# A change to a kernel

A Trainium2 kernel in raw Bass. Each change is traced through the code before it is run; then its result is given, and at the end why.

## The inputs

From the reference program:

~~~python
kernel_name = 'mk_adj_preln_d2_adj_512_ff51d0'
_drawn_inputs = setup_inputs
def setup_inputs(seed: int = 0):
    np.random.seed(seed)
    _w = jnp.asarray
    def _rec_inputs():
        import jax
        import jax.numpy as jnp
        _gk = jax.random.key(seed)
        x = -0.000125 + 0.9999 * jax.random.normal(jax.random.fold_in(_gk, 1), (16, 1024, 512), jnp.float32)
        _a = jax.random.bernoulli(jax.random.fold_in(_gk, 2), 0.03125, (1024, 1024))
        _af = _a.astype(jnp.float32)
        adj = _af
        return x, adj
    x, adj = _rec_inputs()
    def _L0_gnn_setup():
        import jax, jax.numpy as jnp
        import numpy as np
        ALPHA = 0.2
        key = jax.random.key(seed)
        k0, k1, k2, k3 = jax.random.split(key, 4)
        B, N, C, F = (64, 1024, 512, 512)
        x = jax.random.normal(k0, (B, N, C), dtype=jnp.float32)
        W = jax.random.normal(k1, (C, F), dtype=jnp.float32) * (1.414 / np.sqrt(C + F))
        a = jax.random.normal(k2, (2 * F, 1), dtype=jnp.float32) * (1.414 / np.sqrt(2 * F + 1))
        beta = jnp.ones((1,), dtype=jnp.float32)
        mask = (jax.random.uniform(k3, (N, N)) < 0.3).astype(jnp.float32)
        return {'x': x, 'W': W, 'a': a, 'beta': beta, 'mask': mask}
    _L0_gnn_all = _L0_gnn_setup()
    _L0_gnn_in = {k: v for k, v in _L0_gnn_all.items() if k in ('W', 'a', 'beta', )}
    del _L0_gnn_all
    def _L1_gnn_setup():
        import jax, jax.numpy as jnp
        import numpy as np
        B, N, D, O = (8, 4096, 512, 512)
        key = jax.random.key(seed)
        k1, k2, k3, k4 = jax.random.split(key, 4)
        x = jax.random.normal(k1, (B, N, D), dtype=jnp.float32)
        adj = jax.random.uniform(k2, (N, N), dtype=jnp.float32)
        weight = jax.random.normal(k3, (D, O), dtype=jnp.float32) * 0.02
        bias = jax.random.normal(k4, (O,), dtype=jnp.float32) * 0.02
        return {'x': x, 'adj': adj, 'weight': weight, 'bias': bias}
    _L1_gnn_all = _L1_gnn_setup()
    _L1_gnn_in = {k: v for k, v in _L1_gnn_all.items() if k in ('weight', 'bias', )}
    del _L1_gnn_all
    return {
        "x": x,
        "adj": adj,
        "L0_gnn_W": _L0_gnn_in["W"],
        "L0_gnn_a": _L0_gnn_in["a"],
        "L0_gnn_beta": _L0_gnn_in["beta"],
        "L1_gnn_weight": _L1_gnn_in["weight"],
        "L1_gnn_bias": _L1_gnn_in["bias"],
    }
def setup_inputs(seed=0):
    import zlib
    import numpy as np
    out = dict(_drawn_inputs(seed))
    spreads = {}
    factors = {'L0_gnn_a': 8.0, 'L1_gnn_bias': 8.0}
    for name, (base, spread) in spreads.items():
        noise = np.random.default_rng([zlib.crc32(name.encode()), seed]).standard_normal(out[name].shape)
        drawn = base * np.exp(spread * noise) if base else spread * noise
        out[name] = jnp.asarray(drawn.astype(out[name].dtype))
    for name, factor in factors.items():
        out[name] = (out[name] * factor).astype(out[name].dtype)
    return out
~~~

## The kernel

This version passes the check below. Parts that the changes do not touch are left out, as marked.

~~~python
from contextlib import ExitStack
import concourse.bass as bass
from concourse import mybir
F32 = mybir.dt.float32
F16 = mybir.dt.float16
I32 = mybir.dt.int32
ALU = mybir.AluOpType
ACT = mybir.ActivationFunctionType
AX = mybir.AxisListType
ABSMAX = bass.bass_isa.ReduceOp.absmax
P = 128
SLOTS = 32
STAGES = 3
EPS = 1e-5
SLOPE = 0.2
HUGE = 3.0e38
TINY = 1.0e-30
# ... lines 18 to 30 stand in the diff
BLOCKS = [("att", 0, 1), ("y", 0, 2), ("y", 1, 2), ("out", 0, 2), ("gw", 0, 1), ("att", 1, 1), ("out", 1, 2), ("gw", 1, 1)]
def tile_at(times, time):
    return times.index(time) if time in times else None
def tiles_at(times, time):
    return [n for n, t in enumerate(times) if t == time]
class Batch:
    def __init__(self, pair, offset):
        self.pair, self.offset = pair, offset
        self.number = 2 * pair + offset
        self.parity = offset % 2
    def count(self, per_batch, done):
# ... lines 42 to 47 stand in the diff
def two_layers(nc, x, adj, W, a, beta, weight, bias, out):
    B, N, C = x.shape
    T = N // P
    K = C // P
    HALF = N // 2
    TH = T // 2
# ... lines 54 to 64 stand in the diff
        for r in (B, B + 1):
            iteration(edge(r), edge(r - 1))
    with ExitStack() as ctx:
        def sb(name, shape, dt):
            return ctx.enter_context(nc.sbuf_tensor(name, shape, dt))
        def sem(name):
            return ctx.enter_context(nc.semaphore(name))
        ident = sb("ident", [P, P], F32)
# ... lines 73 to 78 stand in the diff
        pow2 = sb("pow2", [P, 5], F32)
        inv2 = sb("inv2", [P, 5], F32)
        scale = sb("scale", [P, 7], F32)
        w_scale, w2_scale, adj_scale, p_scale, g_scale, z_scale, o_scale = (scale[:, k:k + 1] for k in range(7))
        inexact = sb("inexact", [P, 1], I32)
        v_cols = sb("v_cols", [P, 2 * K], F32)
        v_rows = sb("v_rows", [P, 2, C], F32)
        bias_rows = sb("bias_rows", [P, C], F32)
        w_hi = sb("w_hi", [P, K, C], F16)
        w_lo = sb("w_lo", [P, K, C], F16)
        w2_hi = sb("w2_hi", [P, K, C], F16)
        w2_lo = sb("w2_lo", [P, K, C], F16)
        adjT_hi = sb("adjT_hi", [P, T, N], F16)
        adjT_lo = sb("adjT_lo", [P, T, N], F16)
# ... lines 93 to 105 left out
        adj_in = sb("adj_in", [P, 2, N], F32)
        probs = sb("probs", [P, 2, N], F32)
# ... lines 108 to 113 left out
        rows_hi = sb("rows_hi", [P, 2, N], F16)
        rows_lo = sb("rows_lo", [P, 2, N], F16)
        PT = sb("PT", [P, 2, T, N], F16)
        PT_hi, PT_lo = PT[:, 0], PT[:, 1]
        gT_hi = sb("gT_hi", [P, K, HALF], F16)
        gT_lo = sb("gT_lo", [P, K, HALF], F16)
        elu = sb("elu", [P, 2, C], F32)
        x1 = sb("x1", [P, T, C], F32)
        stats1 = sb("stats1", [P, T, 6], F32)
        mean1 = sb("mean1", [P, T, 2], F32)
        var1 = sb("var1", [P, T], F32)
        rstd1 = sb("rstd1", [P, T], F32)
        shift1 = sb("shift1", [P, T], F32)
        h1 = sb("h1", [P, 2, C], F32)
        h1_hi = sb("h1_hi", [P, T, C], F16)
# ... lines 129 to 139 stand in the diff
        w2_loaded = sem("w2_loaded")
# ... lines 141 to 159 stand in the diff
        x_reloaded = [sem(f"x_reloaded{k}") for k in range(T)]
        stored = [sem(f"stored{k}") for k in range(T)]
        stats0_taken = sem("stats0_taken")
        mean0_ready = sem("mean0_ready")
        var0_ready = sem("var0_ready")
        rstd0_ready = sem("rstd0_ready")
        shift0_ready = sem("shift0_ready")
        h0_ready = sem("h0_ready")
# ... lines 168 to 175 left out
        masked_ready = sem("masked_ready")
# ... lines 177 to 203 left out
        yT_hi_ready = sem("yT_hi_ready")
# ... lines 205 to 208 left out
        def wait_apart(eng, *waits):
            waits = [(sem, value if isinstance(value, int) else eng.to_reg(value)) for sem, value in waits]
            eng.wait_ge(consts_ready, 4)
            for sem, value in waits:
                at_least(eng, sem, value)
        block = ctx.enter_context(nc.Block())
        @block.sync
        def _(sp):
            sp.dma_start(W_in.rearrange("p (k c) -> p k c", k=K), W.rearrange("(k p) c -> p k c", p=P)).then_inc(w_loaded, 16)
# ... lines 218 to 227 stand in the diff
                for n in tiles_at(OUT, time):
                    sp.wait_ge(result_ready, b.count(T, n + 1))
# ... lines 230 to 237 stand in the diff
                                   (att_done, b.count(T, TH * (n // TH + 1) - T)))
                    for rows, turned in ((rows_hi, PT_hi), (rows_lo, PT_lo)):
                        sp.dma_start_transpose(turned[:, :, n * P:(n + 1) * P], rows[:, n % 2, :])\
                            .then_inc(rows_turned[n % 2], 16)
                for n in tiles_at(LOAD_X, time):
                    at_least(sp, h0_ready, b.count(T, n + 1 - 4))
# ... lines 244 to 256 stand in the diff
        @block.gpsimd
        def _(pool):
            pool.memset(ident[:, :], 0.0).then_inc(consts_ready, 1)
            pool.memset(ones[:, :], 1.0).then_inc(consts_ready, 1)
            pool.memset(minus_half[:, :], -0.5).then_inc(consts_ready, 1)
            pool.wait_ge(consts_ready, 1)
            pool.affine_select(out=ident[:, :], in_=ident[:, :], compare_op=ALU.not_equal, fill=1.0, base=0,
                               pattern=[[-1, P]], channel_multiplier=1).then_inc(consts_ready, 1)
            pool.wait_ge(consts_ready, 4)
            pool.wait_ge(v_cols_ready, 2 * K)
# ... lines 267 to 278 stand in the diff
                                   ALU.mult, ALU.add).then_inc(var_sem, 1)
                pool.wait_ge(var_sem, b.count(T, n + 1))
                pool.tensor_tensor(rstd[:, n:n + 1], var[:, n:n + 1], minus_half[:, :], ALU.pow).then_inc(rstd_sem, 1)
                wait_apart(pool, (rstd_sem, b.count(T, n + 1)))
                pool.tensor_scalar(shift[:, n:n + 1], mean[:, n, 0:1], rstd[:, n:n + 1], -1.0,
                                   ALU.mult, ALU.mult).then_inc(shift_sem, 1)
            def step(b, time):
                for n in tiles_at([t + 1 for t in GW], time):
                    norm_scale(b, n, mean1_ready, mean1, var1_ready, var1, rstd1_ready, rstd1, shift1_ready, shift1)
                for n in tiles_at([t + 1 for t in PRE], time):
                    wait_apart(pool, (masked_ready, b.count(T, n + 1)))
                    pool.tensor_scalar(minus_top[:, n:n + 1], top[:, n:n + 1], -1.0, None, ALU.mult)\
                        .then_inc(minus_top_ready, 1)
                for n in tiles_at([t + 2 for t in PRE], time):
                    wait_apart(pool, (exp_ready, b.count(T, n + 1)),
                                     (diag_added, b.count(T, n + 1 - T)))
                    pool.tensor_scalar(beta_denom[:, n:n + 1], denom[:, b.parity, n:n + 1], betas[:, 0:1], None, ALU.mult)\
# ... lines 296 to 302 stand in the diff
                        .then_inc(s2_diag_ready, 1)
                for n in tiles_at([t + 3 for t in GW], time):
                    pool.wait_ge(h1_hi_ready, b.count(T, n + 1))
                    pool.tensor_tensor(h1_lo[:, n, :], h1[:, n % 2, :], h1_hi[:, n, :], ALU.subtract)\
                        .then_inc(h1_lo_ready, 1)
                for n in tiles_at([t + 5 for t in GW], time):
                    pool.tensor_tensor(x1[:, n, :], x1[:, n, :], bias_rows[:, :], ALU.add).then_inc(x1_bias_ready, 1)
                for n in tiles_at([t + 2 for t in LN0], time):
                    pool.wait_ge(h0_hi_ready, b.count(T, n + 1))
                    at_least(pool, att_done, b.count(T, -T))
                    pool.tensor_tensor(h0_lo[:, b.parity, n, :], h0[:, n % 2, :], h0_hi[:, b.parity, n, :], ALU.subtract)\
                        .then_inc(h0_lo_ready, 1)
            def group(b, time):
                for n in tiles_at(GW, time):
# ... lines 317 to 326 stand in the diff
        @block.scalar
# ... lines 328 to 338 stand in the diff
                    at_least(act, rows_turned[n % 2], b.count(128, 32 * (n // 2)))
                    act.activation(rows_hi[:, n % 2, :], probs[:, n % 2, :], ACT.Copy, scale=p_scale)\
                        .then_inc(rows_hi_ready, 1)
                for n in tiles_at([t + 2 for t in PRE], time):
                    act.wait_ge(minus_top_ready, b.count(T, n + 1))
                    act.activation(probs[:, n % 2, :], probs[:, n % 2, :], ACT.Exp, bias=minus_top[:, n:n + 1],
                                   accum_out=denom[:, b.parity, n:n + 1]).then_inc(exp_ready, 1)
                for n in tiles_at([t + 3 for t in GW], time):
                    act.wait_ge(h1_ready, b.count(T, n + 1))
                    act.activation(h1_hi[:, n, :], h1[:, n % 2, :], ACT.Copy).then_inc(h1_hi_ready, 1)
                for n in tiles_at([t + 2 for t in GW], time):
                    act.wait_ge(shift1_ready, b.count(T, n + 1))
                    at_least(act, h1_lo_ready, b.count(T, n + 1 - 2))
                    act.activation(h1[:, n % 2, :], x1[:, n, :], ACT.Relu, bias=shift1[:, n:n + 1],
                                   scale=rstd1[:, n:n + 1]).then_inc(h1_ready, 1)
                for n in tiles_at([t + 2 for t in LN0], time):
                    act.wait_ge(h0_ready, b.count(T, n + 1))
                    at_least(act, att_done, b.count(T, -T))
                    act.activation(h0_hi[:, b.parity, n, :], h0[:, n % 2, :], ACT.Copy).then_inc(h0_hi_ready, 1)
                for n in tiles_at([t + 1 for t in LN0], time):
                    act.wait_ge(shift0_ready, b.count(T, n + 1))
                    at_least(act, h0_lo_ready, b.count(T, n + 1 - 2))
                    at_least(act, s2_ready, b.count(T, n + 1 - 2))
                    act.activation(h0[:, n % 2, :], x_in[:, n % 4, :], ACT.Relu, bias=shift0[:, n:n + 1],
                                   scale=rstd0[:, n:n + 1]).then_inc(h0_ready, 1)
# ... lines 364 to 371 stand in the diff
                for n in tiles_at(ATT, time):
                    half, c = divmod(n, K)
                    act.wait_ge(att_done, b.count(T, n + 1))
                    act.activation(gT_hi[:, c, :], sums[c][:, :], ACT.Copy, scale=g_scale).then_inc(gT_hi_ready, 1)
                for n in tiles_at(GW, time):
                    act.wait_ge(gw_done, b.count(T, n + 1))
                    act.wait_ge(z_rows_ready, b.count(1, 1))
                    at_least(act, x1_ready, b.count(T, n + 1 - 2))
                    act.activation(elu[:, n % 2, :], sums[n % 4][:, :], ACT.Exp, scale=z_rows[:, b.parity, n:n + 1])\
                        .then_inc(elu_exp_ready, 1)
                for n in tiles_at(Y, time):
# ... lines 383 to 393 stand in the diff
        @block.vector
        def _(dve):
            dve.wait_ge(w_loaded, 16)
            dve.wait_ge(a_loaded, 32)
            for k in range(2 * K):
                if k >= 1:
# ... lines 400 to 452 stand in the diff
                    dve.scalar_tensor_tensor(rows_lo[:, n % 2, :], probs[:, n % 2, :], p_scale, rows_hi[:, n % 2, :],
                                             ALU.mult, ALU.subtract).then_inc(rows_lo_ready, 1)
                for n in tiles_at([t + 3 for t in PRE], time):
                    own = probs[:, n % 2, n * P:(n + 1) * P]
                    dve.wait_ge(beta_denom_ready, b.count(T, n + 1))
                    dve.scalar_tensor_tensor(own, ident[:, :], beta_denom[:, n:n + 1], own, ALU.mult, ALU.add)\
                        .then_inc(diag_added, 1)
                if time == RECIP:
                    dve.wait_ge(exp_ready, b.count(T, T))
                    at_least(dve, z_rows_ready, b.count(1, 0))
                    dve.reciprocal(inv_denom[:, :], denom[:, b.parity, :]).then_inc(inv_denom_ready, 1)
                    dve.wait_ge(inv_denom_ready, b.count(1, 1))
                    dve.tensor_scalar(z_rows[:, b.parity, :], inv_denom[:, :], z_scale, None, ALU.mult).then_inc(z_rows_ready, 1)
                for n in tiles_at([t + 1 for t in GW], time):
                    dve.wait_ge(x1_ready, b.count(T, n + 1))
                    dve.bn_stats(stats1[:, n, :], x1[:, n, :]).then_inc(stats1_taken, 1)
                    wait_apart(dve, (stats1_taken, b.count(T, n + 1)))
                    dve.bn_aggr(mean1[:, n, :], stats1[:, n, :]).then_inc(mean1_ready, 1)
                for n in tiles_at([t + 1 for t in PRE], time):
                    own = probs[:, n % 2, :]
                    dve.wait_ge(scores_ready, b.count(T, n + 1))
                    dve.scalar_tensor_tensor(own, own, SLOPE, own, ALU.mult, ALU.max).then_inc(leaky_ready, 1)
                    wait_apart(dve, (leaky_ready, b.count(T, n + 1)),
                                    (adj_loaded[n % 2], b.count(64, 16 * (n // 2 + 1))))
                    dve.tensor_tensor_reduce(own, own, adj_in[:, n % 2, :], 1.0, -HUGE, ALU.mult, ALU.max, top[:, n:n + 1])\
                        .then_inc(masked_ready, 1)
                for n in tiles_at([t + 2 for t in LN0], time):
                    dve.wait_ge(h0_ready, b.count(T, n + 1))
                    at_least(dve, s2_ready, b.count(T, n))
                    dve.tensor_tensor_reduce(junk[:, :], h0[:, n % 2, :], v_rows[:, 0, :], 1.0, 0.0, ALU.mult, ALU.add,
                                             s1[:, b.parity, n:n + 1]).then_inc(s1_ready, 1)
                    dve.wait_ge(s1_ready, b.count(T, n + 1))
                    dve.tensor_tensor_reduce(junk[:, :], h0[:, n % 2, :], v_rows[:, 1, :], 1.0, 0.0, ALU.mult, ALU.add,
                                             s2[:, n:n + 1]).then_inc(s2_ready, 1)
                for n in tiles_at(LN0, time):
# ... lines 488 to 491 left out
            def group(b, time):
                for n in tiles_at(ATT, time):
                    c = n % K
                    dve.wait_ge(gT_hi_ready, b.count(T, n + 1))
                    dve.scalar_tensor_tensor(gT_lo[:, c, :], sums[c][:, :], g_scale, gT_hi[:, c, :], ALU.mult, ALU.subtract)\
                        .then_inc(gT_lo_ready, 1)
                for n in tiles_at(GW, time):
                    own = elu[:, n % 2, :]
                    dve.wait_ge(elu_exp_ready, b.count(T, n + 1))
                    dve.tensor_scalar(own, own, 1.0, -1.0, ALU.min, ALU.add).then_inc(elu_low_ready, 1)
                    dve.wait_ge(elu_low_ready, b.count(T, n + 1))
                    dve.scalar_tensor_tensor(own, sums[n % 4][:, :], z_rows[:, b.parity, n:n + 1], own, ALU.mult, ALU.max)\
                        .then_inc(elu_ready, 1)
# ... lines 505 to 511 stand in the diff
                    dve.wait_ge(out_done, b.count(T, n + 1))
                    dve.wait_ge(x1_bias_ready, b.count(T, n + 1))
                    dve.scalar_tensor_tensor(x1[:, n, :], sums[n % 4][:, :], o_scale, x1[:, n, :], ALU.mult, ALU.add)\
                        .then_inc(result_ready, 1)
            def iteration(batches, _):
# ... lines 517 to 522 stand in the diff
        @block.tensor
# ... lines 524 to 549 stand in the diff
                    present = batches if back <= k else last_batches
                    if stage in present:
                        at_least(pe, emptied[kind], present[stage].count(T, TH * half + i + 1))
                        return
            def products(bank, pairs):
                for j, (stationary, moving) in enumerate(pairs):
                    last = pe.matmul(bank, stationary, moving, start=(j == 0), stop=(j == len(pairs) - 1))
                return last
            def group(b, time, batches, last_batches):
                bank_free((time % SLOTS) // TH, time % TH, batches, last_batches)
                for n in tiles_at(ATT, time):
                    half, c = divmod(n, K)
                    cols, rows = slice(c * P, (c + 1) * P), slice(half * HALF, (half + 1) * HALF)
                    if c == 0:
                        for turned in rows_turned:
                            pe.wait_ge(turned, b.count(128, 64 * (half + 1)))
                        pe.wait_ge(h0_lo_ready, b.count(T, T))
                    products(sums[c][:, :], [
                        pair for j in range(T) for pair in (
                            (h0_hi[:, b.parity, j, cols], PT_hi[:, j, rows]),
                            (h0_hi[:, b.parity, j, cols], PT_lo[:, j, rows]),
                            (h0_lo[:, b.parity, j, cols], PT_hi[:, j, rows]))
# ... lines 572 to 577 stand in the diff
                            (gT_hi[:, c, rows], w_hi[:, c, :]),
                            (gT_hi[:, c, rows], w_lo[:, c, :]),
                            (gT_lo[:, c, rows], w_hi[:, c, :]))
                    ]).then_inc(gw_done, 1)
                for n in tiles_at(Y, time):
                    half, d = divmod(n, K)
                    cols, rows = slice(d * P, (d + 1) * P), slice(half * HALF, (half + 1) * HALF)
                    if n == 0:
# ... lines 586 to 592 stand in the diff
                        pe.matmul(bank, h1_hi[:, j, cols], adjT_hi[:, j, rows], start=False, stop=False)
                    for j in range(T):
                        last = pe.matmul(bank, h1_lo[:, j, cols], adjT_hi[:, j, rows], start=False, stop=(j == T - 1))
                    last.then_inc(y_done, 1)
                for n in tiles_at(OUT, time):
                    rows = slice(n * P, (n + 1) * P)
                    pe.wait_ge(yT_lo_ready, b.count(T, TH * (n // TH + 1)))
                    products(sums[n % 4][:, :], [
                        pair for d in range(K) for pair in (
                            (yT_hi[:, d, rows], w2_hi[:, d, :]),
                            (yT_hi[:, d, rows], w2_lo[:, d, :]),
# ... lines 604 to 613 stand in the diff
                    for stage in batches:
                        time = SLOTS * stage + slot
                        if time in ATT + GW + Y + OUT:
# ... lines 617 to 623 stand in the diff
    import numpy as _np
    import concourse.bacc as _bacc
    from concourse import mybir as _mybir
    from concourse.bass_utils import run_bass_kernel_spmd as _run
    nc = _bacc.Bacc("TRN2", target_bir_lowering=False, num_devices=1, dynamic_dma_scratch_size=1024)
    arrays, args = {}, []
    for name in _INS:
        a = _np.ascontiguousarray(inputs[name])
        arrays[f"in_{name}_dram"] = a
        args.append(nc.dram_tensor(f"in_{name}_dram", a.shape, _mybir.dt.from_np(a.dtype), kind="ExternalInput").ap())
    for i, (shape, dtype) in enumerate(_OUTS):
        dt = _mybir.dt.from_np(_np.dtype(dtype))
        args.append(nc.dram_tensor(f"out_{i}_dram", shape, dt, kind="ExternalOutput").ap())
# ... lines 637 to 639 left out
~~~

## The check

Each version is built for the chip and then run in the instruction-level simulator with its race detector on. The run must end, and the outputs must be finite and agree with the reference within bounds. A version can fail by a data race, a semaphore race, a deadlock, NaN or inf, wrong values, a read of memory that it has not written, or a refusal by the build. The simulator fills memory that was never written with NaN and refuses most reads of bytes that still belong to an earlier tile. The race detector takes semaphore waits and drains, with what follows from them, as order. Queue order serves between TensorE's matmuls and transposes, except in the row-tile case below; on another engine it does not order a compute instruction's write after an earlier compute instruction's read, whatever the distance. It also counts as data races, when nothing orders them, two engines on one PSUM bank and 32-partition quadrant, reads included; two matmuls from different row tiles of one tiling mode into one bank and quadrant; and two Pool instructions in which different Q7 cores both read or both write the same 16 partitions, the cores being counted from each operand's start partition. A wait on an engine's compute instruction covers its earlier compute instructions. Most reads of SBUF or PSUM bytes last written under another tensor's name are refused, padding included.

## Change 1, to the kernel above

~~~diff
--- before.py
+++ after.py
@@ -18,13 +18,21 @@
 EXPONENT = 0x7F800000
 H_SCALE = 2.0 ** 11
 TOP = 2.0 ** 14
+Y_SCALE = 2.0 ** 10
 LN0 = [0, 1, 2, 4, 6, 8, 10, 11]
-PRE = [17, 19, 22, 25, 32, 35, 38, 41]
+SPREAD = [6, 7, 8, 10, 12, 14, 16, 17]
+PRE = [18, 19, 22, 25, 34, 36, 40, 44]
 RECIP = PRE[7] + 4
 ATT = [32, 33, 34, 35, 52, 53, 54, 55]
 GW = [48, 49, 50, 51, 60, 61, 62, 63]
 Y = [68, 69, 70, 71, 72, 73, 74, 75]
 OUT = [76, 77, 78, 79, 88, 89, 90, 91]
+SUM_ADJ = [0, 1, 2, 3, 4, 5, 6, 7]
+SUM_W = [1, 5]
+SCALES = 13
+SPLIT = [29, 37]
+PARTS = [t + 2 for t in PRE]
+INEXACT = PARTS[7] + 3
 LOAD_X = [0, 0, 0, 0] + [t + 2 for t in LN0[:4]]
 LOAD_ADJ = [8, 11] + [t + 2 for t in PRE[:6]]
 RELOAD_X = [t - SLOTS + 1 for t in OUT]
@@ -42,6 +50,9 @@
         return (2 * per_batch) * self.pair + (per_batch * self.offset + done)
     def before(self):
         return Batch(self.pair, self.offset - 1)
+    @property
+    def first(self):
+        return isinstance(self.number, int) and self.number == 0
 def at_least(eng, sem, value):
     if not isinstance(value, int) or value > 0:
         eng.wait_ge(sem, value)
@@ -54,11 +65,13 @@
     assert (T, K, W.shape[1], weight.shape[1]) == (8, 4, C, C)
     def live(pair, r):
         return {s: Batch(pair, r - s) for s in range(STAGES)}
-    def run(eng, iteration):
+    def run(eng, iteration, before_loop=None):
         def edge(r):
             return {s: b for s, b in live(0, r).items() if 0 <= b.offset < B}
         for r in range(2):
             iteration(edge(r), edge(r - 1))
+        if before_loop:
+            before_loop()
         with eng.Fori(0, (B - 2) // 2) as pair:
             for r in (2, 3):
                 iteration(live(pair, r), live(pair, r - 1))
@@ -73,6 +86,8 @@
         ones = sb("ones", [P, P], F32)
         minus_half = sb("minus_half", [P, 1], F32)
         betas = sb("betas", [P, 1], F32)
+        adj_sums = sb("adj_sums", [P, T], F32)
+        low_sums = sb("low_sums", [P, T], F32)
         peak = sb("peak", [P, 4], F32)
         peaks = sb("peaks", [P, 4], F32)
         bound = sb("bound", [P, 5], F32)
@@ -129,11 +144,13 @@
         h1_lo = sb("h1_lo", [P, T, C], F16)
         yT_hi = sb("yT_hi", [P, K, N], F16)
         yT_lo = sb("yT_lo", [P, K, N], F16)
-        W_in = probs[:, :, :].rearrange("p u n -> p (u n)")
-        w2_in = x1[:, 0:K, :].rearrange("p k c -> p (k c)")
+        W_in = x1[:, 0:K, :].rearrange("p k c -> p (k c)")
+        w2_in = x1[:, K:2 * K, :].rearrange("p k c -> p (k c)")
         a_rows = h1
-        v_diag = adj_in[:, 0, :].rearrange("p (k i) -> p k i", k=2 * K)
-        adj_all = PT[:, :, :, :].rearrange("p l t n -> p (l t n)").bitcast(F32).rearrange("p (t n) -> p t n", t=T)
+        v_diag = rows_hi[:, :, :].rearrange("p u n -> p (u n)").bitcast(F32).rearrange("p (k i) -> p k i", k=2 * K)
+        abs_w = probs[:, :, :].rearrange("p u n -> p (u n)")
+        adj_rows_hi, adj_rows_lo = (yT[:, :, :] for yT in (yT_hi, yT_lo))
+        abs_low = h1_lo[:, :, :].rearrange("p (k u) c -> p k (u c)", k=4)
         s2_rows = [ctx.enter_context(nc.psum_tensor(f"s2_rows{k}", [P, N], F32)) for k in range(2)]
         sums = [ctx.enter_context(nc.psum_tensor(f"sums{k}", [P, C], F32)) for k in range(4)]
         w_loaded = sem("w_loaded")
@@ -141,19 +158,23 @@
         a_loaded = sem("a_loaded")
         bias_loaded = sem("bias_loaded")
         beta_loaded = sem("beta_loaded")
-        adj_all_loaded = sem("adj_all_loaded")
         consts_ready = sem("consts_ready")
         v_cols_ready = sem("v_cols_ready")
         v_diag_ready = sem("v_diag_ready")
         v_spread = sem("v_spread")
         v_rows_ready = sem("v_rows_ready")
+        w_summed = sem("w_summed")
+        sum_loaded = [sem(f"sum_loaded{k}") for k in range(2)]
+        adj_summed = sem("adj_summed")
         peak_ready = sem("peak_ready")
         peaks_ready = sem("peaks_ready")
         scale_step = sem("scale_step")
+        w_hi_ready = sem("w_hi_ready")
         w_split = sem("w_split")
-        adj_turned = sem("adj_turned")
-        adjT_hi_ready = sem("adjT_hi_ready")
-        adjT_lo_ready = sem("adjT_lo_ready")
+        adj_hi_ready = sem("adj_hi_ready")
+        adj_lo_ready = sem("adj_lo_ready")
+        low_summed = sem("low_summed")
+        adj_turned = [sem(f"adj_turned{k}") for k in range(4)]
         inexact_ready = sem("inexact_ready")
         x_loaded = [sem(f"x_loaded{k}") for k in range(4)]
         adj_loaded = [sem(f"adj_loaded{k}") for k in range(2)]
@@ -218,10 +239,6 @@
             for k in range(2):
                 sp.dma_start(a_rows[:, k, :], a[k * C:(k + 1) * C, 0].partition_broadcast(P)).then_inc(a_loaded, 16)
             sp.dma_start(betas[:, :], beta.partition_broadcast(P)).then_inc(beta_loaded, 16)
-            for t in range(T):
-                sp.dma_start(adj_all[:, t, :], adj[t * P:(t + 1) * P, :]).then_inc(adj_all_loaded, 16)
-            sp.dma_start(w2_in.rearrange("p (k c) -> p k c", k=K), weight.rearrange("(k p) c -> p k c", p=P)).then_inc(w2_loaded, 16)
-            sp.dma_start(bias_rows[:, :], bias.partition_broadcast(P)).then_inc(bias_loaded, 16)
             def tile_of(tensor, b, n):
                 return tensor[bass.ds(b.number, 1), n * P:(n + 1) * P, :].rearrange("o p c -> (o p) c")
             def step(b, time):
@@ -230,8 +247,8 @@
                     sp.dma_start(tile_of(out, b, n), x1[:, n, :]).then_inc(stored[n], 16)
                 for n in tiles_at(RELOAD_X, time):
                     at_least(sp, stored[n], b.count(16, 0))
-                    if b.offset == 0:
-                        sp.wait_ge(w_split, 4)
+                    if b.first:
+                        sp.wait_ge(w_split, 1 + n // K)
                     sp.dma_start(x1[:, n, :], tile_of(x, b, n)).then_inc(x_reloaded[n], 16)
                 for n in tiles_at([t + 5 for t in PRE], time):
                     wait_apart(sp, (rows_lo_ready, b.count(T, n + 1)),
@@ -244,13 +261,32 @@
                     sp.dma_start(x_in[:, n % 4, :], tile_of(x, b, n)).then_inc(x_loaded[n % 4], 16)
                 for n in tiles_at(LOAD_ADJ, time):
                     at_least(sp, masked_ready, b.count(T, n + 1 - 2))
-                    if b.offset == 0 and n == 0:
-                        sp.wait_ge(v_spread, 1)
+                    if b.first and n == 0:
+                        sp.wait_ge(adj_summed, T)
+                    elif b.first and n >= 2:
+                        sp.wait_ge(adj_lo_ready, n + 1 - 2)
                     sp.dma_start(adj_in[:, n % 2, :], adj[n * P:(n + 1) * P, :]).then_inc(adj_loaded[n % 2], 16)
+            def setup(time):
+                for n in tiles_at(SUM_ADJ, time):
+                    if n >= 2:
+                        sp.wait_ge(adj_summed, n + 1 - 2)
+                    sp.dma_start(adj_in[:, n % 2, :], adj[n * P:(n + 1) * P, :]).then_inc(sum_loaded[n % 2], 16)
+                if time == SUM_W[1] - 3:
+                    sp.dma_start(w2_in.rearrange("p (k c) -> p k c", k=K), weight.rearrange("(k p) c -> p k c", p=P))\
+                        .then_inc(w2_loaded, 16)
+                if time == SUM_W[1]:
+                    sp.dma_start(bias_rows[:, :], bias.partition_broadcast(P)).then_inc(bias_loaded, 16)
+                for n in tiles_at([t + 1 for t in PARTS], time):
+                    sp.wait_ge(adj_lo_ready, n + 1)
+                    for rows, turned in ((adj_rows_hi, adjT_hi), (adj_rows_lo, adjT_lo)):
+                        sp.dma_start_transpose(turned[:, :, n * P:(n + 1) * P], rows[:, n % 4, :])\
+                            .then_inc(adj_turned[n % 4], 16)
             def iteration(batches, _):
                 for slot in range(SLOTS):
                     for stage in sorted(batches, reverse=True):
                         step(batches[stage], SLOTS * stage + slot)
+                        if batches[stage].first:
+                            setup(SLOTS * stage + slot)
             run(sp, iteration)
             for n in range(T):
                 sp.wait_ge(stored[n], 16 * B)
@@ -267,12 +303,7 @@
             for k in range(2 * K):
                 pool.tensor_scalar(v_diag[:, k, :], ident[:, :], v_cols[:, k:k + 1], None, ALU.mult)\
                     .then_inc(v_diag_ready, 1)
-            pool.wait_ge(peak_ready, 3)
-            pool.partition_all_reduce(peaks[:, 0:3], peak[:, 0:3], P, ABSMAX).then_inc(peaks_ready, 1)
-            pool.wait_ge(peak_ready, 4)
-            pool.partition_all_reduce(peaks[:, 3:4], peak[:, 3:4], P, ABSMAX).then_inc(peaks_ready, 1)
             pool.wait_ge(beta_loaded, 16)
-            pool.wait_ge(bias_loaded, 16)
             def norm_scale(b, n, mean_sem, mean, var_sem, var, rstd_sem, rstd, shift_sem, shift):
                 wait_apart(pool, (mean_sem, b.count(T, n + 1)))
                 pool.tensor_scalar(var[:, n:n + 1], mean[:, n, 1:2], H_SCALE ** -2, EPS * H_SCALE ** -2,
@@ -296,7 +327,7 @@
                         .then_inc(beta_denom_ready, 1)
                 for n in tiles_at(LN0, time):
                     norm_scale(b, n, mean0_ready, mean0, var0_ready, var0, rstd0_ready, rstd0, shift0_ready, shift0)
-                for n in tiles_at([t + 3 for t in LN0], time):
+                for n in tiles_at([t - 1 for t in SPREAD], time):
                     wait_apart(pool, (s2_ready, b.count(T, n + 1)),
                                      (s2_spread, b.count(T, n + 1 - 2)))
                     pool.tensor_scalar(s2_diag[:, n % 2, :], ident[:, :], s2[:, n:n + 1], None, ALU.mult)\
@@ -317,10 +348,21 @@
                     pool.wait_ge(elu_ready, b.count(T, n + 1))
                     pool.wait_ge(x_reloaded[n], b.count(16, 16))
                     pool.tensor_tensor(x1[:, n, :], x1[:, n, :], elu[:, n % 2, :], ALU.add).then_inc(x1_ready, 1)
+            def setup(time):
+                if time == SCALES - 1:
+                    pool.wait_ge(w_summed, 2)
+                    pool.wait_ge(peak_ready, 1)
+                    pool.partition_all_reduce(peaks[:, 0:3], peak[:, 0:3], P, ABSMAX).then_inc(peaks_ready, 1)
+                    pool.wait_ge(bias_loaded, 16)
+                if time == INEXACT:
+                    pool.wait_ge(peak_ready, 2)
+                    pool.partition_all_reduce(peaks[:, 3:4], peak[:, 3:4], P, ABSMAX).then_inc(peaks_ready, 1)
             def iteration(batches, _):
                 for slot in range(SLOTS):
                     for stage in sorted(batches, reverse=True):
                         step(batches[stage], SLOTS * stage + slot)
+                        if batches[stage].first:
+                            setup(SLOTS * stage + slot)
                     for stage in batches:
                         group(batches[stage], SLOTS * stage + slot)
             run(pool, iteration)
@@ -328,11 +370,33 @@
         def _(act):
             act.wait_ge(v_spread, 1)
             act.activation(v_rows[:, :, :].rearrange("p k c -> p (k c)"), s2_rows[0][:, :], ACT.Copy).then_inc(v_rows_ready, 1)
-            act.wait_ge(scale_step, 13)
-            for t in range(T):
-                act.wait_ge(adj_turned, t + 1)
-                act.activation(adjT_hi[:, :, t * P:(t + 1) * P], s2_rows[(t + 1) % 2][:, :].rearrange("p (t i) -> p t i", t=T),
-                               ACT.Copy, scale=adj_scale).then_inc(adjT_hi_ready, 1)
+            def setup(time):
+                for n in tiles_at(SUM_ADJ, time):
+                    act.wait_ge(sum_loaded[n % 2], 16 * (n // 2 + 1))
+                    act.activation(adj_in[:, n % 2, :], adj_in[:, n % 2, :], ACT.Abs, accum_out=adj_sums[:, n:n + 1])\
+                        .then_inc(adj_summed, 1)
+                for k in tiles_at(SUM_W, time):
+                    act.wait_ge((w_loaded, w2_loaded)[k], 16)
+                    if k == 1:
+                        act.wait_ge(w_summed, 1)
+                    act.activation(abs_w, (W_in, w2_in)[k], ACT.Abs, accum_out=peak[:, k:k + 1]).then_inc(w_summed, 1)
+                if time == SCALES:
+                    act.wait_ge(scale_step, 13)
+                for k in tiles_at(SPLIT, time):
+                    act.activation((w_hi, w2_hi)[k][:, :, :].rearrange("p k c -> p (k c)"), (W_in, w2_in)[k], ACT.Copy,
+                                   scale=(w_scale, w2_scale)[k]).then_inc(w_hi_ready, 1)
+                for n in tiles_at(PARTS, time):
+                    act.wait_ge(adj_loaded[n % 2], 16 * (n // 2 + 1))
+                    if n >= 4:
+                        act.wait_ge(adj_turned[n % 4], 32)
+                    act.activation(adj_rows_hi[:, n % 4, :], adj_in[:, n % 2, :], ACT.Copy, scale=adj_scale)\
+                        .then_inc(adj_hi_ready, 1)
+                for n in tiles_at([t + 1 for t in PARTS], time):
+                    act.wait_ge(adj_lo_ready, n + 1)
+                    if n >= 4:
+                        act.wait_ge(low_summed, n + 1 - 4)
+                    act.activation(abs_low[:, n % 4, :], adj_rows_lo[:, n % 4, :], ACT.Abs, accum_out=low_sums[:, n:n + 1])\
+                        .then_inc(low_summed, 1)
             def step(b, time):
                 for n in tiles_at([t + 4 for t in PRE], time):
                     act.wait_ge(diag_added, b.count(T, n + 1))
@@ -364,8 +428,8 @@
                 for n in tiles_at(PRE, time):
                     act.wait_ge(s2_spread, b.count(T, T))
                     at_least(act, rows_lo_ready, b.count(T, n + 1 - 2))
-                    if b.offset == 0:
-                        act.wait_ge(w_split, 2)
+                    if b.first and n == 0:
+                        act.wait_ge(w_summed, 2)
                     act.activation(probs[:, n % 2, :], s2_rows[b.parity][:, :], ACT.Identity, bias=s1[:, b.parity, n:n + 1])\
                         .then_inc(scores_ready, 1)
             def group(b, time):
@@ -383,11 +447,13 @@
                     half, d = divmod(n, K)
                     act.wait_ge(y_done, b.count(T, n + 1))
                     act.activation(yT_hi[:, d, half * HALF:(half + 1) * HALF], sums[d][:, :], ACT.Copy,
-                                   scale=1.0 / (TOP * H_SCALE)).then_inc(yT_hi_ready, 1)
+                                   scale=Y_SCALE / (TOP * H_SCALE)).then_inc(yT_hi_ready, 1)
             def iteration(batches, _):
                 for slot in range(SLOTS):
                     for stage in sorted(batches, reverse=True):
                         step(batches[stage], SLOTS * stage + slot)
+                        if batches[stage].first:
+                            setup(SLOTS * stage + slot)
                     for stage in batches:
                         group(batches[stage], SLOTS * stage + slot)
             run(act, iteration)
@@ -400,53 +466,54 @@
                     dve.wait_ge(v_cols_ready, k)
                 dve.tensor_tensor_reduce(junk[:, :], W_in[:, (k % K) * C:(k % K + 1) * C], a_rows[:, k // K, :],
                                          1.0 / H_SCALE, 0.0, ALU.mult, ALU.add, v_cols[:, k:k + 1]).then_inc(v_cols_ready, 1)
-            dve.tensor_reduce(peak[:, 0:1], W_in, AX.X, ALU.max, apply_absolute_value=True).then_inc(peak_ready, 1)
-            dve.wait_ge(w2_loaded, 16)
-            dve.tensor_reduce(peak[:, 1:2], w2_in, AX.X, ALU.max, apply_absolute_value=True).then_inc(peak_ready, 1)
-            dve.wait_ge(adj_all_loaded, 16 * T)
-            dve.tensor_reduce(peak[:, 2:3], adj_all.rearrange("p t n -> p (t n)"), AX.X, ALU.max,
-                              apply_absolute_value=True).then_inc(peak_ready, 1)
-            dve.wait_ge(beta_loaded, 16)
-            dve.scalar_tensor_tensor(bound[:, 4:5], betas[:, :], -1.0, betas[:, :], ALU.mult, ALU.max).then_inc(scale_step, 1)
-            dve.wait_ge(scale_step, 1)
-            dve.tensor_scalar(bound[:, 3:4], bound[:, 4:5], float(N), 1.0, ALU.mult, ALU.add).then_inc(scale_step, 1)
-            dve.wait_ge(scale_step, 2)
-            dve.tensor_scalar(bound[:, 4:5], bound[:, 4:5], 1.0, None, ALU.add).then_inc(scale_step, 1)
-            dve.wait_ge(peaks_ready, 1)
-            dve.tensor_scalar(bound[:, 0:3], peaks[:, 0:3], TINY, None, ALU.max).then_inc(scale_step, 1)
-            dve.wait_ge(scale_step, 4)
-            dve.tensor_scalar(pow2[:, :].bitcast(I32), bound[:, :].bitcast(I32), EXPONENT, None, ALU.bitwise_and)\
-                .then_inc(scale_step, 1)
-            dve.wait_ge(scale_step, 5)
-            dve.reciprocal(inv2[:, :], pow2[:, :]).then_inc(scale_step, 1)
-            dve.wait_ge(scale_step, 6)
-            dve.tensor_scalar(scale[:, 0:4], inv2[:, 0:4], TOP, None, ALU.mult).then_inc(scale_step, 1)
-            dve.tensor_scalar(bound[:, 0:1], pow2[:, 3:4], 1.0 / (H_SCALE * TOP), None, ALU.mult).then_inc(scale_step, 1)
-            dve.tensor_scalar(bound[:, 1:2], pow2[:, 4:5], 1.0 / TOP, None, ALU.mult).then_inc(scale_step, 1)
-            dve.tensor_scalar(bound[:, 2:3], pow2[:, 2:3], 1.0 / TOP, None, ALU.mult).then_inc(scale_step, 1)
-            dve.wait_ge(scale_step, 10)
-            dve.tensor_tensor(g_scale, bound[:, 0:1], inv2[:, 4:5], ALU.mult).then_inc(scale_step, 1)
-            dve.tensor_tensor(z_scale, bound[:, 1:2], pow2[:, 0:1], ALU.mult).then_inc(scale_step, 1)
-            dve.tensor_tensor(o_scale, bound[:, 2:3], pow2[:, 1:2], ALU.mult).then_inc(scale_step, 1)
-            dve.wait_ge(scale_step, 13)
-            for step_at, (whole, factor, hi, lo) in enumerate([(W_in, w_scale, w_hi, w_lo), (w2_in, w2_scale, w2_hi, w2_lo)]):
-                dve.tensor_scalar(whole, whole, factor, None, ALU.mult).then_inc(scale_step, 1)
-                dve.wait_ge(scale_step, 14 + step_at)
-                dve.tensor_copy(hi[:, :, :].rearrange("p k c -> p (k c)"), whole).then_inc(w_split, 1)
-                dve.wait_ge(w_split, 2 * step_at + 1)
-                dve.tensor_tensor(lo[:, :, :].rearrange("p k c -> p (k c)"), whole, hi[:, :, :].rearrange("p k c -> p (k c)"),
-                                  ALU.subtract).then_inc(w_split, 1)
-            for t in range(T):
-                dve.wait_ge(adjT_hi_ready, t + 1)
-                dve.scalar_tensor_tensor(adjT_lo[:, :, t * P:(t + 1) * P], s2_rows[(t + 1) % 2][:, :].rearrange("p (t i) -> p t i", t=T),
-                                         adj_scale, adjT_hi[:, :, t * P:(t + 1) * P], ALU.mult, ALU.subtract)\
-                    .then_inc(adjT_lo_ready, 1)
-            dve.wait_ge(adjT_lo_ready, T)
-            dve.tensor_reduce(peak[:, 3:4], adjT_lo[:, :, :].rearrange("p t n -> p (t n)"), AX.X, ALU.max,
-                              apply_absolute_value=True).then_inc(peak_ready, 1)
-            dve.wait_ge(peaks_ready, 2)
-            dve.tensor_scalar(inexact[:, :], peaks[:, 3:4], 0.0, None, ALU.is_gt).then_inc(inexact_ready, 1)
-            dve.wait_ge(v_rows_ready, 1)
+            def scales():
+                dve.wait_ge(beta_loaded, 16)
+                dve.scalar_tensor_tensor(bound[:, 4:5], betas[:, :], -1.0, betas[:, :], ALU.mult, ALU.max).then_inc(scale_step, 1)
+                dve.wait_ge(scale_step, 1)
+                dve.tensor_scalar(bound[:, 3:4], bound[:, 4:5], float(N), 1.0, ALU.mult, ALU.add).then_inc(scale_step, 1)
+                dve.wait_ge(scale_step, 2)
+                dve.tensor_scalar(bound[:, 4:5], bound[:, 4:5], 1.0, None, ALU.add).then_inc(scale_step, 1)
+                dve.wait_ge(peaks_ready, 1)
+                dve.tensor_scalar(bound[:, 0:3], peaks[:, 0:3], TINY, None, ALU.max).then_inc(scale_step, 1)
+                dve.wait_ge(scale_step, 4)
+                dve.tensor_scalar(pow2[:, :].bitcast(I32), bound[:, :].bitcast(I32), EXPONENT, None, ALU.bitwise_and)\
+                    .then_inc(scale_step, 1)
+                dve.wait_ge(scale_step, 5)
+                dve.reciprocal(inv2[:, :], pow2[:, :]).then_inc(scale_step, 1)
+                dve.wait_ge(scale_step, 6)
+                dve.tensor_scalar(scale[:, 0:4], inv2[:, 0:4], TOP, None, ALU.mult).then_inc(scale_step, 1)
+                dve.tensor_scalar(bound[:, 0:1], pow2[:, 3:4], 1.0 / (H_SCALE * TOP), None, ALU.mult).then_inc(scale_step, 1)
+                dve.tensor_scalar(bound[:, 1:2], pow2[:, 4:5], 1.0 / TOP, None, ALU.mult).then_inc(scale_step, 1)
+                dve.tensor_scalar(bound[:, 2:3], pow2[:, 2:3], 1.0 / (TOP * Y_SCALE), None, ALU.mult).then_inc(scale_step, 1)
+                dve.wait_ge(scale_step, 10)
+                dve.tensor_tensor(g_scale, bound[:, 0:1], inv2[:, 4:5], ALU.mult).then_inc(scale_step, 1)
+                dve.tensor_tensor(z_scale, bound[:, 1:2], pow2[:, 0:1], ALU.mult).then_inc(scale_step, 1)
+                dve.tensor_tensor(o_scale, bound[:, 2:3], pow2[:, 1:2], ALU.mult).then_inc(scale_step, 1)
+                dve.wait_ge(scale_step, 13)
+            def setup(time):
+                if time == LN0[0] + 1:
+                    dve.wait_ge(v_rows_ready, 1)
+                if time == SCALES - 2:
+                    dve.wait_ge(adj_summed, T)
+                    dve.tensor_reduce(peak[:, 2:3], adj_sums[:, :], AX.X, ALU.max).then_inc(peak_ready, 1)
+                if time == SCALES:
+                    scales()
+                for k in tiles_at(SPLIT, time):
+                    hi, lo = ((w_hi, w_lo), (w2_hi, w2_lo))[k]
+                    dve.wait_ge(w_hi_ready, k + 1)
+                    dve.scalar_tensor_tensor(lo[:, :, :].rearrange("p k c -> p (k c)"), (W_in, w2_in)[k], (w_scale, w2_scale)[k],
+                                             hi[:, :, :].rearrange("p k c -> p (k c)"), ALU.mult, ALU.subtract).then_inc(w_split, 1)
+                for n in tiles_at(PARTS, time):
+                    dve.wait_ge(adj_hi_ready, n + 1)
+                    if n >= 4:
+                        dve.wait_ge(low_summed, n + 1 - 4)
+                    dve.scalar_tensor_tensor(adj_rows_lo[:, n % 4, :], adj_in[:, n % 2, :], adj_scale, adj_rows_hi[:, n % 4, :],
+                                             ALU.mult, ALU.subtract).then_inc(adj_lo_ready, 1)
+                if time == INEXACT:
+                    dve.wait_ge(low_summed, T)
+                    dve.tensor_reduce(peak[:, 3:4], low_sums[:, :], AX.X, ALU.max).then_inc(peak_ready, 1)
+                    dve.wait_ge(peaks_ready, 2)
+                    dve.tensor_scalar(inexact[:, :], peaks[:, 3:4], 0.0, None, ALU.is_gt).then_inc(inexact_ready, 1)
             def step(b, time):
                 for n in tiles_at([t + 4 for t in PRE], time):
                     dve.wait_ge(rows_hi_ready, b.count(T, n + 1))
@@ -505,7 +572,7 @@
                 for n in tiles_at(Y, time):
                     half, d = divmod(n, K)
                     dve.wait_ge(yT_hi_ready, b.count(T, n + 1))
-                    dve.scalar_tensor_tensor(yT_lo[:, d, half * HALF:(half + 1) * HALF], sums[d][:, :], 1.0 / (TOP * H_SCALE),
+                    dve.scalar_tensor_tensor(yT_lo[:, d, half * HALF:(half + 1) * HALF], sums[d][:, :], Y_SCALE / (TOP * H_SCALE),
                                              yT_hi[:, d, half * HALF:(half + 1) * HALF], ALU.mult, ALU.subtract)\
                         .then_inc(yT_lo_ready, 1)
                 for n in tiles_at(OUT, time):
@@ -517,6 +584,8 @@
                 for slot in range(SLOTS):
                     for stage in sorted(batches, reverse=True):
                         step(batches[stage], SLOTS * stage + slot)
+                        if batches[stage].first:
+                            setup(SLOTS * stage + slot)
                     for stage in batches:
                         group(batches[stage], SLOTS * stage + slot)
             run(dve, iteration)
@@ -524,26 +593,18 @@
         def _(pe):
             def spread(into, k, diag):
                 return pe.matmul(into[:, k * P:(k + 1) * P], ones[:, :], diag, start=True, stop=True)
-            def turn(rows, into, sem_done):
-                for k in range(T):
-                    last = pe.transpose(into[:, k * P:(k + 1) * P], rows[:, k * P:(k + 1) * P], ident[:, :])
-                last.then_inc(sem_done, 1)
             pe.wait_ge(v_diag_ready, 2 * K)
             pe.wait_ge(consts_ready, 4)
             for k in range(2 * K):
                 last = spread(s2_rows[0], k, v_diag[:, k, :])
             last.then_inc(v_spread, 1)
-            pe.wait_ge(adj_all_loaded, 16 * T)
-            for t in range(T):
-                if t >= 2:
-                    pe.wait_ge(adjT_lo_ready, t - 1)
-                elif t == 1:
-                    pe.wait_ge(v_rows_ready, 1)
-                turn(adj_all[:, t, :], s2_rows[(t + 1) % 2], adj_turned)
-            pe.wait_ge(inexact_ready, 1)
-            adj_has_low = pe.value_load(inexact[0:1, 0:1], min_val=0, max_val=1)
-            pe.wait_ge(w_split, 4)
-            pe.wait_ge(adjT_lo_ready, T)
+            low = []
+            def before_loop():
+                pe.wait_ge(w_split, 2)
+                for turned in adj_turned:
+                    pe.wait_ge(turned, 64)
+                pe.wait_ge(inexact_ready, 1)
+                low.append(pe.value_load(inexact[0:1, 0:1], min_val=0, max_val=1))
             def bank_free(k, i, batches, last_batches):
                 for back in range(1, len(BLOCKS)):
                     kind, half, stage = BLOCKS[k - back]
@@ -572,6 +633,8 @@
                     ]).then_inc(att_done, 1)
                 for n in tiles_at(GW, time):
                     rows = slice((n % TH) * P, (n % TH + 1) * P)
+                    if b.first and n == 0:
+                        pe.wait_ge(w_split, 1)
                     pe.wait_ge(gT_lo_ready, b.count(T, TH * (n // TH + 1)))
                     products(sums[n % 4][:, :], [
                         pair for c in range(K) for pair in (
@@ -586,7 +649,7 @@
                         pe.wait_ge(h1_lo_ready, b.count(T, T))
                     bank = sums[d][:, :]
                     pe.matmul(bank, h1_hi[:, 0, cols], adjT_hi[:, 0, rows], start=True, stop=False)
-                    with pe.If(adj_has_low > 0):
+                    with pe.If(low[0] > 0):
                         for j in range(T):
                             pe.matmul(bank, h1_hi[:, j, cols], adjT_lo[:, j, rows], start=False, stop=False)
                     for j in range(1, T):
@@ -604,10 +667,12 @@
                             (yT_lo[:, d, rows], w2_hi[:, d, :]))
                     ]).then_inc(out_done, 1)
             def step(b, time):
-                for n in tiles_at([t + 4 for t in LN0], time):
+                for n in tiles_at(SPREAD, time):
                     pe.wait_ge(s2_diag_ready, b.count(T, n + 1))
                     if n == 0:
                         at_least(pe, scores_ready, b.count(T, -T))
+                        if b.first:
+                            pe.wait_ge(v_rows_ready, 1)
                     spread(s2_rows[b.parity], n, s2_diag[:, n % 2, :]).then_inc(s2_spread, 1)
             def iteration(batches, last_batches):
                 for slot in range(SLOTS):
@@ -617,7 +682,7 @@
                             group(batches[stage], time, batches, last_batches)
                     for stage in sorted(batches, reverse=True):
                         step(batches[stage], SLOTS * stage + slot)
-            run(pe, iteration)
+            run(pe, iteration, before_loop)
 _INS = ["x", "adj", "L0_gnn_W", "L0_gnn_a", "L0_gnn_beta", "L1_gnn_weight", "L1_gnn_bias"]
 _OUTS = [((16, 1024, 512), "float32")]
 def kernel(**inputs):
~~~

### Trace

1. The hunks in order.
 - Constants: `Y_SCALE`, `SPREAD`, new `PRE`, `SUM_ADJ`, `SUM_W`, `SCALES`, `SPLIT`, `PARTS` = [20,21,24,27,36,38,42,46], `INEXACT` = 49.
 - `Batch.first`; `run` gains `before_loop`.
 - Buffers: `adj_sums` and `low_sums` are new. `W_in` and `w2_in` move into `x1`, and `v_diag` into `rows_hi`. `abs_w` lies over `probs`, `adj_rows_hi/lo` over `yT_hi/lo`, `abs_low` over `h1_lo`. `adj_all` goes.
 - Semaphores: `w_summed`, `sum_loaded`, `adj_summed`, `w_hi_ready`, `adj_hi_ready`, `adj_lo_ready`, `low_summed` and four `adj_turned` come in; `adj_all_loaded` and `adjT_*_ready` go.
 - sync: setup loads move into `setup`; guards on `RELOAD_X` and `LOAD_ADJ`; DMA transposes of adj.
 - gpsimd: the reduces move to times 12 and 49; the `s2_diag` timing changes.
 - scalar: absolute sums, weight hi parts, adj hi parts and `abs_low`.
 - vector: `scales()`, lo parts, the inexact test; `Y_SCALE` enters the scales.
 - tensor: `turn` goes, `before_loop` waits come, `spread` follows `SPREAD`.

2. When does `setup` run? `first` needs an integer `number` equal to 0. In r=0, batch 0 is stage 0 (times 0..31). In r=1, it is stage 1 (times 32..63) beside batch 1 at stage 0 (slots 0..31). Inside `Fori`, `number` is an expression, so `first` is False. All setup times are at most 49, so all are issued. `low` is filled after r=1, before the first Y group (time 68).

3. New views. `rows_hi` holds 2·1024 fp16, which is 1024 fp32 = 8·128, the shape of `v_diag`. Its next writer is the scalar engine at `PRE`+4 = 22, after `act.wait_ge(v_spread, 1)`, so PE has finished reading. `probs` holds 2048 fp32, equal to `W_in`'s 4·512. The second abs waits for `w_summed` 1 and the first `probs` write for `w_summed` 2. `abs_low` is 4 by 1024 over `h1_lo`; Pool writes `h1_lo` at time 51 after `h1_hi_ready`, which covers the scalar engine's abs at 47. All are views of their own tensors, so no foreign-name read arises.

4. `x1` reuse. `RELOAD_X` starts at 45. Tiles 0..3 wait for `w_split` 1 and tiles 4..7 for 2. The lo instruction waits for `w_hi_ready`, and that covers the scalar engine's earlier reads of `W_in` and `w2_in`. Closed by `sp.wait_ge(w_split, 1 + n // K)`.

5. Could the scale chain deadlock? Vector at time 11 waits for `adj_summed` 8, which comes from scalar at times 0..7. Pool at 12 waits for `w_summed` 2 (time 5), `peak_ready` 1, then `bias_loaded` (sync, time 5). Vector at 13 waits for `peaks_ready` 1; scalar at 13 waits for `scale_step` 13. Every wait points to an earlier slot. At 49, vector raises `peak_ready` to 2 before waiting for `peaks_ready` 2. No cycle appears.

6. Values. Sums replace maxima, so `w_scale`, `w2_scale` and `adj_scale` shrink but stay powers of two. An adj row sum near 32 to 50 gives 32, so `adj_scale` is 512 and adj entries stay exact in fp16. W sums near 72 give a scale near 2^8, and hi plus lo still holds enough bits. `y_hat` is y·`Y_SCALE`/pow2, and `o_scale` carries pow2[2]/(TOP·`Y_SCALE`)·pow2[1], which cancels it.

7. Spread timing. Pool builds `s2_diag` at 5,6,7,9,11,13,15,16; `s2_ready` comes at 2,3,4,6,8,10,12,13; PE spreads at 6,7,8,10,12,14,16,17; the first `PRE` is 18. Producers come earlier throughout. The first spread into `s2_rows[0]` waits for `v_rows_ready`, so the setup read of that PSUM is ordered before it.

8. `adj_in` in the summing phase. Loads n = 2..7 wait for `adj_summed` n−1, and `LOAD_ADJ` tile 0 at time 8 waits for `adj_summed` 8. Tile 1 at 11 follows on the same issuing engine after that wait. The in-place abs is therefore complete before either half is overwritten.

9. `adj_in` in the parts phase has new readers. At `PARTS[n]` scalar reads it by `act.activation(adj_rows_hi[:, n % 4, :], adj_in[:, n % 2, :], ...)` and vector by the `adj_rows_lo` subtraction. For batch 0, loads 2..7 occur at 20,21,24,27,36,38. Load 2 waits for `adj_lo_ready` 1, load 7 for 6. That is enough within batch 0: lo n follows hi n through `adj_hi_ready`.

10. Who protects batch 0's tiles 6 and 7 from the next batch's loads? Batch 0 reads tile 6 for parts at `PARTS[6]` = 42 and tile 7 at 46. Batch 1 runs `LOAD_ADJ` tile 0 at slot 8 of r=1, which stands beside batch 0's time 40, and tile 1 at slot 11, beside time 43. Both guards, `if b.first and n == 0` and `elif b.first and n >= 2`, are False for batch 1. Only `at_least(sp, masked_ready, b.count(T, n + 1 - 2))` remains.

11. With numbers: `b.count(8, -1)` is 8·1−1 = 7. `masked_ready` 7 is vector's masking of batch 0's tile 6 at `PRE[6]`+1 = 41. On scalar it implies only the scores at 40. Scalar's hi part of tile 6 is issued at 42, after its Exp of tile 6 in the same slot, and that Exp needs `minus_top`, which follows this same masking. So the released DMA writes `adj_in[:, 0, :]` with tile 0 while scalar and vector have yet to read tile 6 from those bytes.

12. Could something else hold sync back? At slots 0..8 of r=1 sync issues batch 0's loads at 36 and 38, guarded by `adj_lo_ready` 5 and 6. It also issues transposes of parts 4 and 5 (times 37, 39, with `adj_lo_ready` 5 and 6), row transposes at 39, and batch 1's x loads on `h0_ready`. The transpose that waits for `adj_lo_ready` 7 is at 43, after slot 8 in program order. Nothing orders the load after part 6.

13. Could the readers be ordered after the load instead? Scalar waits for `adj_loaded[0]` at 16·(6//2+1) = 64, which batch 0's own tile 6 meets; batch 1's load takes it to 80. No order results in either direction. Tile 1 of batch 1 repeats this: it waits for `masked_ready` 8 (time 45) while part 7 reads `adj_in[:, 1, :]` at 46.

14. Remaining places. `yT` is next written in the loop, after PE's waits of 64 on each `adj_turned`. PE's first GW waits for `w_split` 1 and the loop for 2. Parts with n ≥ 4 wait for `adj_turned` 32 and `low_summed`, which closes row reuse. The Trainium skill's DMA page says two transpose streams must be serialised; both transpose uses here are issued from sync, so there is one stream.

15. Weighing. The single certain fault on the printed lines is batch 1's adj load against batch 0's parts 6 and 7 in `adj_in`: a DMA write and two engines' reads with no order, in r=1 before the loop. If the DMA lands first, wrong adjacency rows would follow, but the missing order shows on any schedule. The forecast is a data race.

Verdict before the run: it fails with a data race (chance of passing: 4 in 100).

### Result

The version failed with a data race.

~~~text
RaceCondition: Single-core race (core 0)
READ(adj_in) without proper synchronization with prior op WRITE(adj_in) that updates adj_loaded0 to 80, but this READ only waited on adj_loaded0 >= 64. The prior op is SDMA packets on HWDGE queue of SP (qSPDynamicHW) engines 0,1,2,3,4,5,6,7,8,9,10,11,12,13,14,15 (#60 on engine 0).
Prior Instruction I-160 :  SP DMACopy wait:S[masked_ready]>=7 out=[dt.float32@adj_in_set:[[2048, 128], [1, 1024]]] in=[dt.float32@in_adj_dram_set:[[1024, 128], [1, 1024]]] queue=qSPDynamicHW mode=Copy oob_is_err=True cce_op=AluOpType.bypass single_packet=False ant_dge_precooked=True  update:S[adj_loaded0]+=16
Current Instruction I-2137 : ACT Activation wait:S[adj_turned2]>=32 out=[dt.float16@yT_hi_set+2048:[[4096, 128], [1, 1024]]] in=[dt.float32@adj_in_set:[[2048, 128], [1, 1024]], 0, dt.float32@scale_set+2:[[7, 128], [1, 1]], 0] func=ActivationFunctionType.Copy  update:S[adj_hi_ready]++1
~~~

## Trying a fix

Steps 10 to 13 found it. I-160 is batch 1's `LOAD_ADJ` tile 0, released by `masked_ready` 7, taking `adj_loaded[0]` to 80. I-2137 is scalar's hi part of tile 6, which waits only for 64. Batch 1's tile 0 needs `adj_lo_ready` 7, and its tile 1 needs 8.

~~~diff
--- before.py
+++ after.py
@@ -266,4 +266,6 @@
                     elif b.first and n >= 2:
                         sp.wait_ge(adj_lo_ready, n + 1 - 2)
+                    elif b.before().first and n < 2:
+                        sp.wait_ge(adj_lo_ready, T + n + 1 - 2)
                     sp.dma_start(adj_in[:, n % 2, :], adj[n * P:(n + 1) * P, :]).then_inc(adj_loaded[n % 2], 16)
             def setup(time):
~~~

Each lo part follows its hi part through `adj_hi_ready`, so 7 and 8 cover both engines' reads of each half. The new risk is a deadlock, because sync now waits at slots 8 and 11 for vector's slots 10 and 14. Parts 6 and 7 need loads from times 36 and 38 and transposes from 25 and 28, and batch 1's x loads end at slot 6, all issued earlier. A hidden second fault is the remaining doubt. Chance of passing: 87 in 100.

The patched version passed the check.

The pass confirms that the two new waits together give the missing order and bring no deadlock in the simulator; the patched version was not run on a chip. It cures the fault for tiles 0 and 1 of batch 1, though no run tested either wait alone. The `masked_ready` waits already held sync at these two loads until vector's slots 9 and 13; the new waits hold it until vector's slots 10 and 14.

## Why change 1 failed

The deciding rule is the check's: only waits and drains, with what follows from them, give this order. In the earlier passing kernel the same `masked_ready` wait was enough, because masking was the loop's last reader of `adj_in`. The Trainium skill's overview calls unsynchronised concurrent access a real hazard. A chip could split tile 0 in place of tile 6 (not run).

The trace in hindsight. The forecast before the first run was right. Steps 10 and 11 decided it, and step 13 gives the two counts that the message prints.

Step 5 is false in "Every wait points to an earlier slot". Scalar's wait for `scale_step` 13 at time 13 is met by vector's `scales()` in that same slot, and vector's wait for `peaks_ready` 2 at 49 is met by gpsimd at 49. Its conclusion stands, since neither pair waits in a circle. Step 1 is also loose on `w2_in`: it already lay in `x1[:, 0:K, :]` and only moves to `x1[:, K:2*K, :]`, while `W_in` alone moves into `x1`; nothing later rests on it.

The tile 1 race of step 13 was not the one reported. The patched version closes it too, with `adj_lo_ready` 8. Its pass also settles the doubts about deadlock and values in the simulator.

To carry over. When a change gives a reused buffer a later reader, check that every load that refills it, the next batch's first loads included, is ordered after the new reader, by its own wait or by what follows from earlier ones. Here the guards named only batch 0 while batch 1 already overlapped it.
